# A change to a kernel

A Trainium2 kernel in raw Bass. Each change is traced through the code before it is run; then its result is given, and at the end why.

## The inputs

From the reference program:

~~~python
kernel_name = 'mk_vit_tower_d1_tok_img256_r4_7facf1'
~~~

The reference program's inputs, by name, type and shape:

~~~text
x: float32 [64, 64, 64, 3]
L0_tok_fc0_w: float32 [3, 32]
L0_tok_fc0_b: float32 [32]
L0_tok_sw0: float32 [32, 32, 20, 20]
L0_tok_cw0: float32 [32, 32]
L0_tok_cb0: float32 [32]
L0_tok_sw1: float32 [32, 32, 20, 20]
L0_tok_cw1: float32 [32, 32]
L0_tok_cb1: float32 [32]
L0_tok_sw2: float32 [32, 32, 20, 20]
L0_tok_cw2: float32 [32, 32]
L0_tok_cb2: float32 [32]
L0_tok_sw3: float32 [32, 32, 20, 20]
L0_tok_cw3: float32 [32, 32]
L0_tok_cb3: float32 [32]
L0_tok_fc1_w: float32 [32, 64]
L0_tok_fc1_b: float32 [64]
L0_tok_fc2_w: float32 [64, 1]
L0_tok_fc2_b: float32 [1]
L0_attn_Wq: float32 [64, 64]
L0_attn_bq: float32 [64]
L0_attn_Wk: float32 [64, 64]
L0_attn_bk: float32 [64]
L0_attn_Wv: float32 [64, 64]
L0_attn_bv: float32 [64]
L0_attn_Wo: float32 [64, 64]
L0_attn_bo: float32 [64]
L0_ffn_gate_w: float32 [64, 16]
L0_ffn_gate_b: float32 [16]
L0_ffn_w1: float32 [16, 64, 128]
L0_ffn_b1: float32 [16, 128]
L0_ffn_w2: float32 [16, 128, 64]
L0_ffn_b2: float32 [16, 64]
L0_ffn_gamma: float32 [64]
L0_ffn_beta: float32 [64]
~~~

## The kernel

This version passes the check below. Parts that the changes do not touch are left out, as marked.

~~~python
import numpy as np
import concourse.bass as bass
from concourse import mybir
from contextlib import ExitStack
IMAGES, H, W, C, MODES, LAYERS = 64, 64, 64, 32, 20, 4
GROUPS = 2
GI = IMAGES // GROUPS
Q = 4
QUADS = GI // Q
WL = W // 2
KH4, KHH = 4, MODES // 4
KHP = 32
SPEC = KHH * MODES * 2
MIXN = 10
MIXS = KHH * MODES // MIXN
MF = MIXN * 2 * GI
F1F = 64
TOK, D, E, F = IMAGES * H, 64, 16, 128
CH = 1024
CT = CH // 128
HALF = 512
EXPERT_STEPS = (CH // HALF) * E
STEPS = {"pe": 13, "act": 13, "dve": 62}
PLACE = {"var1": 5, "n1": 7, "k": 8, "sub": 13, "p0": 17, "p": 18, "o": 19, "h2": 20, "var2": 25, "n2_hl": 29,
         "diff": 35, "g": 50, "var3": 57}
EPS = 1e-5
assert GROUPS <= 2
def dft_constants():
    k, w, h = np.arange(MODES), np.arange(W), np.arange(H)
    ang_w = 2 * np.pi * np.outer(w, k) / W
    ang_h = 2 * np.pi * np.outer(h, k) / H
    cw, sw, chh, shh = np.cos(ang_w), np.sin(ang_w), np.cos(ang_h), np.sin(ang_h)
    fh = np.zeros((2, H, 2, 2, KHP))
    ih = np.zeros((2, 2, KHP, 2, H))
    for a in range(2):
        fh[a, :, a, 0, :MODES], fh[a, :, a, 1, :MODES] = chh, -shh
        ih[a, 0, :MODES, a, :], ih[a, 1, :MODES, a, :] = chh.T, -shh.T
    fw = np.zeros((2, 2, WL, MODES, 2))
    iw = np.zeros((2 * MODES, 2, 2, WL))
    twice = np.where(k == 0, 1.0, 2.0)[:, None]
    for a in range(2):
        c, s = cw[a * WL:(a + 1) * WL], sw[a * WL:(a + 1) * WL]
        fw[a, 0, :, :, 0], fw[a, 1, :, :, 0] = c, s
        fw[a, 0, :, :, 1], fw[a, 1, :, :, 1] = -s, c
        iw[0::2, a, 0], iw[1::2, a, 0] = twice * c.T, -twice * s.T
        iw[0::2, a, 1], iw[1::2, a, 1] = twice * s.T, twice * c.T
    iw3 = np.concatenate([iw.reshape(40, 128)] * 3 + [np.zeros((8, 128))])
    row = np.arange(128)[:, None]
    parts = [fh.reshape(128, 128), ih.reshape(128, 128), iw3, np.eye(128), fw.reshape(128, 40), row // 40 == 2, row // 40 < 2]
    return (np.concatenate(parts, 1) * np.array([0.125] * 384 + [1.0] * 128 + [0.125] * 40 + [1.0] * 2)).astype(np.float32)
def token_tower(nc, x_rows, x_cols, dft, mix_w, conv_w, conv_b, fc0_w, fc0_spec, fc1_w, fc1_b, fc2_w, fc2_b, h_dram):
    f32, f32r = mybir.dt.float32, mybir.dt.float32r
    ALU, ACT, AX = mybir.AluOpType, mybir.ActivationFunctionType, mybir.AxisListType
    ds = bass.ds
    with ExitStack() as ctx:
        def sb(name, shape, dt=f32):
            return ctx.enter_context(nc.sbuf_tensor(name, shape, dt))
        def sem(name):
            return ctx.enter_context(nc.semaphore(name))
# ... lines 60 to 63 left out
        b_cur = sb("b_cur", [128, 1024])
        conv_cur = sb("conv_cur", [128, 128])
        stage_t = sb("stage_t", [128, KHH, 3, 40], f32r)
        pix_h = sb("pix_h", [128, 1024], f32r)
        pix_l = sb("pix_l", [128, 1024], f32r)
        fwd_hh = sb("fwd_hh", [128, 128], f32r)
        fwd_hl = sb("fwd_hl", [128, 128], f32r)
        y_sb = sb("y_sb", [128, KHP, C])
        u_sb = sb("u_sb", [128, 8, C, 4])
        tt_sb = sb("tt_sb", [120, MODES, C], f32r)
        inv_w3 = sb("inv_w3", [120, 128], f32r)
        consts = sb("consts", [128, 554])
        fwd_h, inv_h, inv_w = consts[:, 0:128], consts[:, 128:256], consts[0:120, 256:384]
        in_low, in_high = consts[0:120, 552:553], consts[0:120, 553:554]
# ... lines 78 to 81 left out
        fc1_sb = sb("fc1_sb", [128, 2, 128])
        fc1b_sb = sb("fc1b_sb", [128, 1])
        fc2_sb = sb("fc2_sb", [128, 4, 8])
        fc2b_sb = sb("fc2b_sb", [8, 1])
        h_row = sb("h_row", [128, 2, 512])
        b_last = y_sb[:, :, :].rearrange("p a b -> p (a b)")
        g_sb = sb("g_sb", [128, 2, 512])
        stage_f = [b_cur, h_row[:, :, :].rearrange("p a b -> p (a b)")]
        x_a = [s[:, 0:Q * 96] for s in stage_f]
# ... lines 91 to 96 left out
        ps = ctx.enter_context(nc.psum_tensor("ps", [128, 8, 512], f32))
        x_ps, y_ps, u_ps, t_ps = ps[:, 0:2], ps[:, 2:4], ps[:, 4:6], ps[:, 6:8]
        s_ps = ps[:, 2, 0:SPEC]
        yx_ps, sx_ps = ps[:, 2, 0:Q * 96], ps[0:3 * MODES, 3, 0:Q * 40]
        h_ps = ps[0:8, 7, :]
        ld_const = sem("ld_const")
        init_done, inv_w_cut = sem("init_done"), sem("inv_w_cut")
        ld_x = [sem(f"ld_x{u}") for u in range(2)]
        ld_mix = [sem(f"ld_mix{u}") for u in range(2)]
        pe_x, pe_bt, pe_y, pe_s = sem("pe_x"), sem("pe_bt"), sem("pe_y"), sem("pe_s")
        pe_tt, pe_u, pe_mix, pe_fc1, pe_fc2 = sem("pe_tt"), sem("pe_u"), sem("pe_mix"), sem("pe_fc1"), sem("pe_fc2")
        act_b, act_mix, act_g = sem("act_b"), sem("act_mix"), sem("act_g")
# ... lines 109 to 114 left out
        act_hi, dve_lo, pool_w = sem("act_hi"), sem("dve_lo"), sem("pool_w")
# ... lines 116 to 119 left out
        passed = sem("passed")
        def after(eng, s, n):
            eng.wait_ge(s, n + 1)
        block = ctx.enter_context(nc.Block())
        def image_loop(eng, body):
            body(0, None, 0, True, False)
            with eng.Fori(0, (GI - 2) // 2) as p:
                for k in range(2):
                    body(p * 2 + (1 + k), p * 2 + k, (1 + k) % 2, False, False)
            body(GI - 1, GI - 2, (GI - 1) % 2, False, True)
        NCONST = 7
        def spread(eng, blocks, done, gl, p, u):
            eng.wait_ge(ld_mix[u], (gl * (MIXS // 2) + p) * 16 + 16)
            after(eng, pe_mix, gl * MIXS + p * 2 if isinstance(p, int) and p == 0 else gl * MIXS + p * 2 + u - 1)
            eng.sem_inc(passed, 1)
            for q in blocks:
                rows = slice(q * C, (q + 1) * C)
                last = eng.tensor_copy(mix_slot[u][rows, :, rows], mix_in[u][rows, :, :])
            last.then_inc(done, 1)
        @block.sync
        def _(sp):
            for s in counted:
                sp.sem_inc(s, 1)
            for dst, src in ((consts[:, :], dft), (conv_sb[:, :, :], conv_w),
                             (convb_raw[:, :], conv_b), (fc1_sb[:, :, :], fc1_w), (fc1b_sb[:, :], fc1_b),
                             (fc2_sb[:, :, :], fc2_w), (fc2b_sb[:, :], fc2_b.to_broadcast([8, 1]))):
                sp.dma_start(dst, src).then_inc(ld_const, 16)
            def load_x(q, u, free):
                after(sp, pe_lift, free)
                sp.dma_start(x_a[u], x_rows[ds(q, 1)].rearrange("q p f -> p (q f)")).then_inc(ld_x[u], 16)
                sp.dma_start(x_b[u], x_cols[ds(q, 1)].rearrange("q p f -> p (q f)")).then_inc(ld_x[u], 16)
            def load_mix(s, u, free):
                after(sp, dve_spread, free)
                after(sp, pool_spread, free)
                sp.dma_start(mix_in[u][:, :, :].rearrange("p m o -> p (m o)"),
                             mix_w[ds(s, 1)].rearrange("s p f -> p (s f)")).then_inc(ld_mix[u], 16)
# ... lines 156 to 184 left out
        def _(gp):
            gp.wait_ge(init_done, 3)
            with gp.Fori(0, GROUPS) as g:
                def weights(layer):
                    gl = g * LAYERS + layer
                    after(gp, pool_b, (g * (LAYERS - 1) + layer) * GI)
                    after(gp, pe_x, gl * GI)
                    gp.sem_inc(passed, 1)
                    gp.tensor_copy(conv_cur[:, :], conv_sb[:, ds(layer, 1), :].rearrange("p a b -> p (a b)")).then_inc(pool_w, 1)
                    after(gp, pool_w, gl + 1)
                    for u in range(2):
# ... lines 196 to 200 left out
                with gp.Fori(0, LAYERS - 1) as layer:
                    weights(layer)
                    gp.sem_inc(passed, 1)
                    with gp.Fori(0, GI) as i:
                        after(gp, act_b, (g * LAYERS + layer) * GI + i + 1)
                        gp.sem_inc(passed, 1)
                        gp.tensor_copy(stored_b[:, ds(i, 1), :].rearrange("p a b -> p (a b)"), b_cur[:, :]).then_inc(pool_b, 1)
                weights(LAYERS - 1)
        @block.tensor
        def _(pe):
            mm = pe.matmul
            pe.wait_ge(ld_const, 16 * NCONST)
            pe.wait_ge(init_done, 3)
            pe.wait_ge(inv_w_cut, 6)
            def transpose_pixels(v, f):
                after(pe, act_b, v + 1)
                for b in range(8):
                    last = pe.transpose(t_ps[:, b // 4, (b % 4) * 128:(b % 4 + 1) * 128], b_cur[:, b * 128:(b + 1) * 128], ident)
                last.then_inc(pe_bt, 1)
            def forward_h(f):
                after(pe, dve_s, f)
                after(pe, act_hi, f + 1)
                for a in range(2):
                    mm(y_ps[:, a, :], fwd_hh[:, :], pix_h[:, a * 512:(a + 1) * 512], start=True, stop=False)
                    mm(y_ps[:, a, :], fwd_hl[:, :], pix_h[:, a * 512:(a + 1) * 512], start=False, stop=False)
                after(pe, dve_lo, f + 1)
                for a in range(2):
                    last = mm(y_ps[:, a, :], fwd_hh[:, :], pix_l[:, a * 512:(a + 1) * 512], start=False, stop=True)
                last.then_inc(pe_y, 1)
            def forward_w(f):
                after(pe, dve_y, f + 1)
                y = y_sb[:, :, :].rearrange("p k c -> p (k c)")
                for k in range(KHH):
                    last = mm(s_ps[:, k * 40:(k + 1) * 40], y[:, k * 128:(k + 1) * 128], fwd_w, start=True, stop=True)
                last.then_inc(pe_s, 1)
            def transpose_spec(v, f_before):
                after(pe, dve_t, v + 1)
                after(pe, act_hi, f_before)
                after(pe, dve_lo, f_before)
                pe.sem_inc(passed, 1)
                for k in range(KHH):
                    last = pe.transpose(t_ps[0:120, k // 4, (k % 4) * 128:(k % 4 + 1) * 128],
                                        stage_t[:, k, :, :].rearrange("p a b -> p (a b)").bitcast(f32), ident)
                last.then_inc(pe_tt, 1)
            def inverse_w(v):
                after(pe, dve_tt, v + 1)
                after(pe, dve_u, v)
                t = tt_sb[:, :, :].rearrange("p k o -> p (k o)")
                mm(u_ps[:, 0, :], inv_w3[:, :], t[:, 0:512], start=True, stop=True)
                mm(u_ps[:, 1, 0:128], inv_w3[:, :], t[:, 512:640], start=True, stop=True).then_inc(pe_u, 1)
            def convolve(v, i):
                after(pe, act_b, v)
                for a in range(2):
                    mm(x_ps[:, a, :], conv_cur[:, :], stored_b[:, ds(i, 1), a * 512:(a + 1) * 512].rearrange("p a b -> p (a b)"),
                       start=True, stop=False, skip_group_check=True)
            def inverse_h(v):
                after(pe, dve_u, v + 1)
                for b in range(8):
                    last = mm(x_ps[:, b // 4, (b % 4) * 128:(b % 4 + 1) * 128], u_sb[:, b, :, :].rearrange("p o w -> p (o w)"), inv_h,
                              start=False, stop=b % 4 == 3, skip_group_check=True)
                last.then_inc(pe_x, 1)
            def mix(g, layer):
                gl = g * LAYERS + layer
                after(pe, dve_s, (g * (LAYERS - 1) + layer) * GI)
                after(pe, dve_lift, (g + 1) * QUADS)
                after(pe, act_b, (g * LAYERS + layer) * GI)
                after(pe, act_hi, (g * (LAYERS - 1) + layer) * GI)
                after(pe, dve_lo, (g * (LAYERS - 1) + layer) * GI)
                after(pe, pool_w, gl + 1)
                after(pe, act_b0, (g + 1) * QUADS * 8)
                pe.sem_inc(passed, 1)
                with pe.Fori(0, MIXS // 2) as p:
                    for u, dst in ((0, (x_ps, y_ps)), (1, (t_ps, u_ps))):
                        done = gl * (MIXS // 2) + p
                        after(pe, dve_spread, gl * MIXS + p * 2 + u + 1)
                        after(pe, pool_spread, gl * MIXS + p * 2 + u + 1)
                        after(pe, (dve_mix, act_mix)[u], done)
                        for m in range(MIXN):
                            src = spec[:, ds((p * 2 + u) * MIXN + m, 1), :, :].rearrange("p a r i -> p (a r i)")
                            for k in range(2):
                                o = dst[k][0:64].rearrange("p a b -> p (a b)")[:, m * 2 * GI:(m + 1) * 2 * GI]
                                last = mm(o, mix_slot[u][:, m, k * 64:(k + 1) * 64], src, start=True, stop=True)
                        last.then_inc(pe_mix, 1)
                done = (gl + 1) * (MIXS // 2)
                after(pe, dve_mix, done)
                after(pe, act_mix, done)
            with pe.Fori(0, GROUPS) as g:
# ... lines 288 to 290 left out
                def quad(q, loads, u):
                    pe.wait_ge(ld_x[u], loads)
                    pe.sem_inc(passed, 1)
                    mm(yx_ps, fwd_h, x_a[u], start=True, stop=True).then_inc(pe_yx, 1)
                    def fc0(b):
                        after(pe, act_b0, q * 8 + max(b - 1, 0))
                        pe.sem_inc(passed, 1)
                        mm(x_ps[:, b % 2, :], fc0_sb[:, b * 128:(b + 1) * 128], x_b[u], start=True, stop=True).then_inc(pe_b0, 1)
                    for b in range(4):
                        fc0(b)
# ... lines 301 to 319 left out
                with pe.Fori(0, LAYERS - 1) as layer:
                    mix(g, layer)
                    v0, f0 = (g * LAYERS + layer) * GI, (g * (LAYERS - 1) + layer) * GI
                    after(pe, pool_b, f0)
                    convolve(v0, 0)
                    transpose_spec(v0, f0)
                    inverse_w(v0)
                    def layer_pass(i, prev, u, first, last):
                        v, f = v0 + i, f0 + i
                        inverse_h(v)
                        if not first:
                            forward_h(f0 + prev)
                        if not last:
                            transpose_spec(v + 1, f)
                            convolve(v + 1, i + 1)
                            inverse_w(v + 1)
                        transpose_pixels(v, f)
                        if not first:
                            forward_w(f0 + prev)
                    image_loop(pe, layer_pass)
                    forward_h(f0 + GI - 1)
                    forward_w(f0 + GI - 1)
                mix(g, LAYERS - 1)
                v0 = (g * LAYERS + LAYERS - 1) * GI
                f_all = (g + 1) * (LAYERS - 1) * GI
                after(pe, pool_b, f_all)
                convolve(v0, 0)
                transpose_spec(v0, f_all)
                inverse_w(v0)
                def fc1(m, c, b):
                    if c >= 2:
                        after(pe, act_g, m * 4 + c - 1)
                    mm(y_ps[:, c % 2, :], fc1_sb[:, c % 2, :], b[:, (c // 2) * 512:(c // 2 + 1) * 512],
                       start=True, stop=True).then_inc(pe_fc1, 1)
                def fc2(m, c):
                    after(pe, act_g, m * 4 + c + 1)
                    mm(h_ps, fc2_sb[:, c, :], g_sb[:, c % 2, :], start=c == 0, stop=c == 3).then_inc(pe_fc2, 1)
                def last_pass(i, prev, u, first, last):
                    v = v0 + i
                    inverse_h(v)
                    if not first:
                        m, b = g * GI + prev, (b_cur, b_last)[1 - u]
                        fc1(m, 0, b)
                        fc1(m, 1, b)
                    if not last:
                        after(pe, dve_h, g * GI + (0 if first else prev))
                        transpose_spec(v + 1, f_all)
                        convolve(v + 1, i + 1)
                        inverse_w(v + 1)
                    if not first:
                        if last:
                            after(pe, dve_h, m)
                        fc2(m, 0)
                        fc1(m, 2, b)
                        fc2(m, 1)
                        fc1(m, 3, b)
                    if not first:
                        fc2(m, 2)
                        fc2(m, 3)
                image_loop(pe, last_pass)
                m, b = g * GI + GI - 1, (b_cur, b_last)[(GI - 1) % 2]
                after(pe, act_b, v0 + GI)
                fc1(m, 0, b)
                fc1(m, 1, b)
                after(pe, dve_h, m)
                fc2(m, 0)
                fc1(m, 2, b)
                fc2(m, 1)
                fc1(m, 3, b)
                fc2(m, 2)
                fc2(m, 3)
                after(pe, dve_h, g * GI + GI)
        @block.scalar
        def _(act):
            x_f = x_ps.rearrange("p a b -> p (a b)")
            t_f = t_ps.rearrange("p a b -> p (a b)")
            def gelu(v, dst):
                after(act, pe_x, v + 1)
                act.activation(dst, x_f, ACT.Gelu).then_inc(act_b, 1)
            with act.Fori(0, GROUPS) as g:
                with act.Fori(0, QUADS) as q:
                    for b in range(8):
                        after(act, pe_b0, (g * QUADS + q) * 8 + b + 1)
                        act.activation(stored_b[:, ds(q * Q, Q), b * 128:(b + 1) * 128],
                                       x_ps[:, b % 2, :].rearrange("p (i f) -> p i f", i=Q), ACT.Copy).then_inc(act_b0, 1)
                def mix_evac(layer):
                    with act.Fori(0, MIXS // 2) as p:
                        gl = g * LAYERS + layer
                        after(act, pe_mix, gl * MIXS + p * 2 + 2)
                        for k, src in enumerate((t_ps, u_ps)):
                            dst = spec[k * 64:(k + 1) * 64, ds((p * 2 + 1) * MIXN, MIXN), :, :].rearrange("p m r i -> p (m r i)")
                            last = act.activation(dst, src[0:64].rearrange("p a b -> p (a b)")[:, 0:MF], ACT.Copy)
                        last.then_inc(act_mix, 1)
                with act.Fori(0, LAYERS - 1) as layer:
                    mix_evac(layer)
                    def layer_pass(i, prev, u, first, last):
                        f = (g * (LAYERS - 1) + layer) * GI + i
                        after(act, pe_bt, f)
                        after(act, pool_b, f)
                        gelu((g * LAYERS + layer) * GI + i, b_cur[:, :])
                        after(act, pe_bt, f + 1)
                        after(act, pe_y, f)
                        act.activation(pix_h[:, :], t_f, ACT.Copy).then_inc(act_hi, 1)
                    image_loop(act, layer_pass)
                mix_evac(LAYERS - 1)
                after(act, pe_bt, (g + 1) * (LAYERS - 1) * GI)
                after(act, pool_b, (g + 1) * (LAYERS - 1) * GI)
                after(act, pe_s, (g + 1) * (LAYERS - 1) * GI)
                def head(m):
                    for c in range(4):
                        after(act, pe_fc1, m * 4 + c + 1)
                        after(act, pe_fc2, m * 4 + c - 1 if c >= 2 else m * 4)
                        act.activation(g_sb[:, c % 2, :], y_ps[:, c % 2, :], ACT.Gelu, bias=fc1b_sb[:, :]).then_inc(act_g, 1)
                def last_pass(i, prev, u, first, last):
                    gelu((g * LAYERS + LAYERS - 1) * GI + i, b_cur[:, :] if u == 0 else b_last)
                    if not first:
                        head(g * GI + prev)
                image_loop(act, last_pass)
                head(g * GI + GI - 1)
        @block.vector
        def _(dve):
            dve.memset(u_ps, 0.0).then_inc(init_done, 1)
            dve.wait_ge(ld_const, 16 * NCONST)
            dve.tensor_scalar(convb_sb[:, :], convb_raw[:, :], float(H * W) ** 0.5, None, ALU.mult).then_inc(dve_cb, 1)
            after(dve, dve_cb, 1)
            for u in range(2):
                dve.memset(mix_slot[u][:, :, :], 0.0).then_inc(init_done, 1)
            dve.wait_ge(init_done, 3)
            rounded, rest, low = (spec[0:120, 2 * k:2 * k + 2, :, :].rearrange("p a b c -> p (a b c)") for k in range(3))
            rounded = rounded.bitcast(f32r)
            dve.tensor_copy(rounded, inv_w).then_inc(inv_w_cut, 1)
            dve.wait_ge(inv_w_cut, 1)
            dve.tensor_tensor(rest, inv_w, rounded.bitcast(f32), ALU.subtract).then_inc(inv_w_cut, 1)
            dve.wait_ge(inv_w_cut, 2)
            dve.tensor_scalar(low, rest, in_low, None, ALU.mult).then_inc(inv_w_cut, 1)
            dve.wait_ge(inv_w_cut, 3)
            dve.scalar_tensor_tensor(inv_w3[:, :], rounded.bitcast(f32), in_high, low, ALU.mult, ALU.add).then_inc(inv_w_cut, 1)
            dve.wait_ge(inv_w_cut, 4)
            dve.tensor_copy(fwd_hh[:, :], fwd_h).then_inc(inv_w_cut, 1)
            dve.wait_ge(inv_w_cut, 5)
            dve.tensor_tensor(fwd_hl[:, :], fwd_h, fwd_hh[:, :].bitcast(f32), ALU.subtract).then_inc(inv_w_cut, 1)
            def stage_spec(v, i):
                after(dve, pe_tt, v)
                src = spec[:, :, :, ds(i, 1)].rearrange("p (a k) r c -> p a (k r c)", a=KHH)
                for part in (0, 2):
                    dve.tensor_copy(stage_t[:, :, part, :], src).then_inc(dve_high, 1)
                after(dve, dve_high, 2 * v + 2)
                dve.tensor_tensor(stage_t[:, :, 1, :], src, stage_t[:, :, 0, :].bitcast(f32), ALU.subtract).then_inc(dve_t, 1)
            def copy_tt(v):
                after(dve, pe_tt, v + 1)
                after(dve, pe_u, v)
                dve.tensor_copy(tt_sb[:, :, :].rearrange("p k o -> p (k o)"),
                                t_ps[0:120].rearrange("p a b -> p (a b)")[:, 0:640]).then_inc(dve_tt, 1)
            def turn_u(v, n):
                after(dve, pe_u, v + 1)
                after(dve, pe_x, n)
                src = u_ps.rearrange("p a (k o) -> p o (a k)", o=C)
                dve.transpose(u_sb[:, :, :, :].rearrange("p b o w -> p o b w"), src).then_inc(dve_u, 1)
            def split_pixels(f):
                after(dve, act_hi, f + 1)
                after(dve, pe_y, f)
                dve.tensor_tensor(pix_l[:, :], t_ps.rearrange("p a b -> p (a b)"), pix_h[:, :].bitcast(f32),
                                  ALU.subtract).then_inc(dve_lo, 1)
            def turn_y(f):
                after(dve, pe_y, f + 1)
                after(dve, pe_s, f)
                src = y_ps.rearrange("p a (b c w) -> p c (a b) w", b=4, w=4)
                dve.transpose(y_sb[:, :, :].rearrange("p k c -> p c k"), src).then_inc(dve_y, 1)
            def keep_spec(f, i):
                after(dve, pe_s, f + 1)
                dve.tensor_copy(spec[:, :, :, ds(i, 1)].rearrange("p a b c -> p (a b c)"), s_ps).then_inc(dve_s, 1)
            with dve.Fori(0, GROUPS) as g:
                for rows, cols, v in ((slice(0, 97), slice(0, Q * 40), 0.0), (slice(96, 97), slice(0, Q * 40, 40), float(H * W) ** 0.5)):
                    dve.memset(sx_sb[rows, cols], v).then_inc(dve_bias, 1)
                    dve.wait_ge(dve_bias, g * 2 + (1 if v == 0.0 else 2))
                dve.sem_inc(passed, 1)
                for u in range(2):
                    spread(dve, range(3), dve_spread, g * LAYERS, 0, u)
                with dve.Fori(0, QUADS) as p:
# ... lines 499 to 513 left out
                    last.then_inc(dve_lift, 1)
                def mix_evac(layer):
                    gl = g * LAYERS + layer
                    def keep(p):
                        after(dve, pe_mix, gl * MIXS + p * 2 + 1)
                        for k, src in enumerate((x_ps, y_ps)):
                            dst = spec[k * 64:(k + 1) * 64, ds((p * 2) * MIXN, MIXN), :, :].rearrange("p m r i -> p (m r i)")
                            last = dve.tensor_copy(dst, src[0:64].rearrange("p a b -> p (a b)")[:, 0:MF])
                        last.then_inc(dve_mix, 1)
                    with dve.Fori(0, MIXS // 2 - 1) as p:
                        spread(dve, range(3), dve_spread, gl, p + 1, 0)
                        keep(p)
                        spread(dve, range(3), dve_spread, gl, p + 1, 1)
                    keep(MIXS // 2 - 1)
                    after(dve, dve_mix, (gl + 1) * (MIXS // 2))
                    mode0 = spec[0:C, 0, 0, :]
                    dve.tensor_tensor(mode0, mode0, convb_sb[:, ds(layer, 1)].to_broadcast([C, GI]), ALU.add).then_inc(dve_cb, 1)
                    after(dve, dve_cb, gl + 2)
                    after(dve, act_mix, (gl + 1) * (MIXS // 2))
                with dve.Fori(0, LAYERS - 1) as layer:
# ... lines 534 to 537 left out
                    turn_u(v0, v0)
                    def layer_pass(i, prev, u, first, last):
                        if not first:
                            split_pixels(f0 + prev)
                        if not last:
                            stage_spec(v0 + i + 1, i + 1)
                        if not first:
                            turn_y(f0 + prev)
                        if not last:
                            copy_tt(v0 + i + 1)
                            turn_u(v0 + i + 1, v0 + i + 1)
                        else:
                            for k in range(2):
                                spread(dve, range(3), dve_spread, g * LAYERS + layer + 1, 0, k)
                        if not first:
                            keep_spec(f0 + prev, prev)
                    image_loop(dve, layer_pass)
                    split_pixels(f0 + GI - 1)
                    turn_y(f0 + GI - 1)
                    keep_spec(f0 + GI - 1, GI - 1)
                mix_evac(LAYERS - 1)
# ... lines 559 to 562 left out
                def keep_h(m, u):
                    after(dve, pe_fc2, (m + 1) * 4)
                    after(dve, st_h[u], (m - u) * 8)
                    dve.tensor_scalar(h_row[0:8, u, :], h_ps, fc2b_sb[:, :], None, ALU.add).then_inc(dve_h, 1)
                def last_pass(i, prev, u, first, last):
                    if not last:
                        stage_spec(v0 + i + 1, i + 1)
                        copy_tt(v0 + i + 1)
                        turn_u(v0 + i + 1, v0 + i + 1)
                    if not first:
                        keep_h(g * GI + prev, 1 - u)
                image_loop(dve, last_pass)
                keep_h(g * GI + GI - 1, (GI - 1) % 2)
def attention_and_experts(nc, h_dram, attn_w, moe_w1, moe_b1, moe_w2, moe_b2, gate_w, gate_b, selector, eye,
                          column_order, ln_gb, out):
    f32, f32r, u32 = mybir.dt.float32, mybir.dt.float32r, mybir.dt.uint32
    ALU, ACT, AX = mybir.AluOpType, mybir.ActivationFunctionType, mybir.AxisListType
    ds = bass.ds
    with ExitStack() as ctx:
        def sb(name, shape, dt=f32):
            return ctx.enter_context(nc.sbuf_tensor(name, shape, dt))
        def sem(name):
            return ctx.enter_context(nc.semaphore(name))
# ... lines 586 to 638 left out
        bank = ctx.enter_context(nc.psum_tensor("bank", [128, 8, 512], f32))
# ... lines 640 to 647 left out
        NATTN, NMOE = 4, 7
# ... lines 649 to 651 left out
        UP_BANK, GATE_BANK = (0, 1, 6), (2, 3, 7)
        HT = CT // 2
        TILES = [range(s * HT, (s + 1) * HT) for s in range(2)]
        PART = [slice(s * HT, (s + 1) * HT) for s in range(2)]
        COLS = [slice(s * HALF, (s + 1) * HALF) for s in range(2)]
        def whole(t):
            names = " ".join("abc"[:len(t.shape) - 1])
            return t[tuple([slice(None)] * len(t.shape))].rearrange(f"p {names} -> p ({names})") if len(t.shape) > 2 else t[:, :]
        @block.sync
        def _(sp):
            for s in counted:
                sp.sem_inc(s, 1)
            def load(c):
                sp.dma_start(h_in[:, :].rearrange("w (b h) -> w b h", h=H),
                             h_dram[ds(c * (CH // H), CH // H)].rearrange("b w h -> w b h")).then_inc(ld_tok, 16)
            out_rows = out.rearrange("b h w -> (b h) w").rearrange("(c t p) w -> c p t w", t=CT, p=128)
            load(0)
            for dst, src in ((ident[:, :], eye), (order[:, :], column_order), (attn_sb[:, :], attn_w),
                             (gb_sb[:, :, :], ln_gb.rearrange("(o a) d -> o a d", o=1).to_broadcast([128, 2, D]))):
                sp.dma_start(dst, src).then_inc(ld_attn, 16)
            for dst, src in moe_loads:
                sp.dma_start(whole(dst), src).then_inc(ld_moe, 16)
            def store(c):
                for s in range(2):
                    sp.wait_ge(t_dve[s], STEPS["dve"] * (c + 1))
                sp.dma_start(out_rows[ds(c, 1)].rearrange("c p t w -> p (c t) w"), tok_o[:, :, :]).then_inc(st_out, 16)
# ... lines 678 to 685 left out
        def _(gp):
            gp.iota(iota_u[:, :], pattern=[[1, E]], base=0, channel_multiplier=0).then_inc(tail_init, 1)
            gp.wait_ge(ld_moe, 16 * NMOE)
            gp.tensor_copy(whole(sel), whole(sel_raw)).then_inc(weights_cut, 1)
            gp.tensor_copy(b2_hl[:, 0, :], b2_raw[:, :]).then_inc(weights_cut, 1)
            gp.tensor_copy(whole(w1_h), whole(w1_raw)).then_inc(weights_cut, 1)
            gp.tensor_copy(w2_hl[:, :, 0, :], w2_raw[:, :, :]).then_inc(weights_cut, 1)
            gp.wait_ge(weights_cut, 4)
            gp.tensor_tensor(b2_hl[:, 1, :], b2_raw[:, :], b2_hl[:, 0, :].bitcast(f32), ALU.subtract).then_inc(weights_cut, 1)
            gp.tensor_tensor(whole(w1_l), whole(w1_raw), whole(w1_h).bitcast(f32), ALU.subtract).then_inc(weights_cut, 1)
            gp.tensor_tensor(w2_hl[:, :, 1, :], w2_raw[:, :, :], w2_hl[:, :, 0, :].bitcast(f32),
                             ALU.subtract).then_inc(weights_cut, 1)
# ... lines 698 to 703 left out
                def when(s, k, total):
                    pe.wait_ge(s, c * total + k)
                nd, na, steps = STEPS["dve"], STEPS["act"], EXPERT_STEPS
                def cols(t):
                    return slice(t % HT * 128, (t % HT + 1) * 128)
                def tok(t):
                    return slice(t * 128, (t + 1) * 128)
# ... lines 711 to 792 left out
                def down(k):
                    half, e = k // E, k % E
                    z = bank[:, 4 + half, :]
                    if e == 0:
                        mm(z, b2_hl[:, :, :].rearrange("p a d -> p (a d)"), gate_t[:, half * HALF:(half + 1) * HALF],
                           start=True, stop=False)
                    w2 = w2_hl[:, e, :, :].rearrange("p a d -> p (a d)")
                    pe.wait_ge(high_done, c * steps + k + 1)
                    mm(z, w2, gated_h[k % 3][:, :], start=False, stop=False)
                    pe.wait_ge(low_done, c * steps + k + 1)
                    mm(z, w2, gated_l[k % 3][:, :], start=False, stop=e == E - 1).then_inc(down_done, 1)
# ... lines 804 to 819 left out
                def when(s, k, total):
                    act.wait_ge(s, c * total + k)
                npe, nd, steps = STEPS["pe"], STEPS["dve"], EXPERT_STEPS
                def flat(v):
                    return v.rearrange("p a b -> p (a b)")
                def root(name):
                    for s in range(2):
                        when(t_dve[s], PLACE[name], nd)
                        act.activation(stat[:, 4, PART[s]], stat[:, 3, PART[s]], ACT.Sqrt).then_inc(t_act[s], 1)
                def copy(dst, src, step):
                    for s in range(2):
                        when(t_pe[s], step, npe)
                        act.activation(dst(s), src(s), ACT.Copy).then_inc(t_act[s], 1)
# ... lines 833 to 848 left out
                def rectify(k):
                    act.wait_ge(up_done, c * steps + k + 1)
                    if k >= 3:
                        act.wait_ge(gated_done, c * steps + k - 2)
                    act.activation(relu[k % 3][:, :], bank[:, UP_BANK[k % 3], :], ACT.Relu,
                                   bias=b1_sb[:, k % E:k % E + 1]).then_inc(relu_done, 1)
                def high(k):
                    act.wait_ge(gated_done, c * steps + k + 1)
                    if k >= 3:
                        act.wait_ge(down_done, c * steps + k - 2)
                    act.activation(gated_h[k % 3][:, :], gated[k % 3][:, :], ACT.Copy).then_inc(high_done, 1)
# ... lines 860 to 880 left out
                def settled(s):
                    dve.wait_ge(t_dve[s], c * nd + count[s])
                def done(s, ins, name=None):
                    count[s] += 1
                    assert name is None or PLACE[name] == count[s], (name, count)
                    ins.then_inc(t_dve[s], 1)
                def when(s, k, total):
                    dve.wait_ge(s, c * total + k)
                def row(s, k):
                    return stat[:, k, PART[s]]
                def wide(v, n=D):
                    return v.unsqueeze(2).to_broadcast([128, HT, n])
                def tiles(s, b):
                    return bank[:, b + s, 0:HT * D].rearrange("p (t d) -> p t d", t=HT)
# ... lines 895 to 1012 left out
                def weigh(k):
                    dve.wait_ge(relu_done, c * steps + k + 1)
                    if k >= 3:
                        dve.wait_ge(high_done, c * steps + k - 2)
                        dve.wait_ge(low_done, c * steps + k - 2)
                    dve.tensor_tensor(gated[k % 3][:, :], relu[k % 3][:, :], bank[:, GATE_BANK[k % 3], :],
                                      ALU.mult).then_inc(gated_done, 1)
                def low(k):
                    dve.wait_ge(high_done, c * steps + k + 1)
                    if k >= 3:
                        dve.wait_ge(down_done, c * steps + k - 2)
                    dve.tensor_tensor(gated_l[k % 3][:, :], gated[k % 3][:, :], gated_h[k % 3][:, :].bitcast(f32),
                                      ALU.subtract).then_inc(low_done, 1)
# ... lines 1026 to 1030 left out
                def z(s):
                    return bank[:, s, :].rearrange("p (t a d) -> p t a d", t=HT, a=2)
# ... lines 1033 to 1052 left out
def kernel(**inputs):
# ... lines 1054 to 1082 left out
    fc1 = _np.zeros((C, 4, 2, 2, F1F), f)
# ... lines 1084 to 1091 left out
    def below(w, b):
        return _np.concatenate([w, b.reshape(1, -1)], 0)
# ... lines 1094 to 1099 left out
    sel = _np.tile(_np.eye(E, dtype=f), (2, 1))[:, :, None].repeat(128, 2).reshape(2 * E, E * 128)
# ... lines 1101 to 1112 left out
    for name, v in arrays.items():
        v = _np.ascontiguousarray(v)
        feed[f"in_{name}"] = v
        args.append(nc.dram_tensor(f"in_{name}", v.shape, _mybir.dt.from_np(v.dtype), kind="ExternalInput").ap())
    out = nc.dram_tensor("out_h", (IMAGES, H, W), _mybir.dt.float32, kind="ExternalOutput").ap()
    h_dram = nc.dram_tensor("h_tokens", (IMAGES, H, W), _mybir.dt.float32, kind="Internal").ap()
# ... lines 1119 to 1123 left out
~~~

## The check

Each version is built for the chip and then run in the instruction-level simulator with its race detector on. The run must end, and the outputs must be finite and agree with the reference within bounds. A version can fail by a data race, a semaphore race, a deadlock, NaN or inf, wrong values, a read of memory that it has not written, or a refusal by the build. The simulator fills memory that was never written with NaN and refuses most reads of bytes that still belong to an earlier tile.

## Change 1, to the kernel above

~~~diff
--- before.py
+++ after.py
@@ -5,6 +5,7 @@
 IMAGES, H, W, C, MODES, LAYERS = 64, 64, 64, 32, 20, 4
 GROUPS = 2
 GI = IMAGES // GROUPS
+UNROLL = 6
 Q = 4
 QUADS = GI // Q
 WL = W // 2
@@ -25,6 +26,7 @@
          "diff": 35, "g": 50, "var3": 57}
 EPS = 1e-5
 assert GROUPS <= 2
+assert (GI - 2) % UNROLL == 0 and UNROLL % 2 == 0
 def dft_constants():
     k, w, h = np.arange(MODES), np.arange(W), np.arange(H)
     ang_w = 2 * np.pi * np.outer(w, k) / W
@@ -84,7 +86,8 @@
         fc2_sb = sb("fc2_sb", [128, 4, 8])
         fc2b_sb = sb("fc2b_sb", [8, 1])
         h_row = sb("h_row", [128, 2, 512])
-        b_last = y_sb[:, :, :].rearrange("p a b -> p (a b)")
+        fc1_h = sb("fc1_h", [128, 2, 128], f32r)
+        fc1_l = sb("fc1_l", [128, 2, 128], f32r)
         g_sb = sb("g_sb", [128, 2, 512])
         stage_f = [b_cur, h_row[:, :, :].rearrange("p a b -> p (a b)")]
         x_a = [s[:, 0:Q * 96] for s in stage_f]
@@ -100,7 +103,7 @@
         yx_ps, sx_ps = ps[:, 2, 0:Q * 96], ps[0:3 * MODES, 3, 0:Q * 40]
         h_ps = ps[0:8, 7, :]
         ld_const = sem("ld_const")
-        init_done, inv_w_cut = sem("init_done"), sem("inv_w_cut")
+        init_done, weights_split = sem("init_done"), sem("weights_split")
         ld_x = [sem(f"ld_x{u}") for u in range(2)]
         ld_mix = [sem(f"ld_mix{u}") for u in range(2)]
         pe_x, pe_bt, pe_y, pe_s = sem("pe_x"), sem("pe_bt"), sem("pe_y"), sem("pe_s")
@@ -123,9 +126,9 @@
         block = ctx.enter_context(nc.Block())
         def image_loop(eng, body):
             body(0, None, 0, True, False)
-            with eng.Fori(0, (GI - 2) // 2) as p:
-                for k in range(2):
-                    body(p * 2 + (1 + k), p * 2 + k, (1 + k) % 2, False, False)
+            with eng.Fori(0, (GI - 2) // UNROLL) as p:
+                for k in range(UNROLL):
+                    body(p * UNROLL + (1 + k), p * UNROLL + k, (1 + k) % 2, False, False)
             body(GI - 1, GI - 2, (GI - 1) % 2, False, True)
         NCONST = 7
         def spread(eng, blocks, done, gl, p, u):
@@ -211,19 +214,19 @@
             mm = pe.matmul
             pe.wait_ge(ld_const, 16 * NCONST)
             pe.wait_ge(init_done, 3)
-            pe.wait_ge(inv_w_cut, 6)
+            pe.wait_ge(weights_split, 8)
             def transpose_pixels(v, f):
                 after(pe, act_b, v + 1)
                 for b in range(8):
                     last = pe.transpose(t_ps[:, b // 4, (b % 4) * 128:(b % 4 + 1) * 128], b_cur[:, b * 128:(b + 1) * 128], ident)
                 last.then_inc(pe_bt, 1)
-            def forward_h(f):
+            def forward_h(v, f):
                 after(pe, dve_s, f)
-                after(pe, act_hi, f + 1)
+                after(pe, act_hi, v + 1)
                 for a in range(2):
                     mm(y_ps[:, a, :], fwd_hh[:, :], pix_h[:, a * 512:(a + 1) * 512], start=True, stop=False)
                     mm(y_ps[:, a, :], fwd_hl[:, :], pix_h[:, a * 512:(a + 1) * 512], start=False, stop=False)
-                after(pe, dve_lo, f + 1)
+                after(pe, dve_lo, v + 1)
                 for a in range(2):
                     last = mm(y_ps[:, a, :], fwd_hh[:, :], pix_l[:, a * 512:(a + 1) * 512], start=False, stop=True)
                 last.then_inc(pe_y, 1)
@@ -233,10 +236,10 @@
                 for k in range(KHH):
                     last = mm(s_ps[:, k * 40:(k + 1) * 40], y[:, k * 128:(k + 1) * 128], fwd_w, start=True, stop=True)
                 last.then_inc(pe_s, 1)
-            def transpose_spec(v, f_before):
+            def transpose_spec(v, before):
                 after(pe, dve_t, v + 1)
-                after(pe, act_hi, f_before)
-                after(pe, dve_lo, f_before)
+                after(pe, act_hi, before)
+                after(pe, dve_lo, before)
                 pe.sem_inc(passed, 1)
                 for k in range(KHH):
                     last = pe.transpose(t_ps[0:120, k // 4, (k % 4) * 128:(k % 4 + 1) * 128],
@@ -264,8 +267,8 @@
                 after(pe, dve_s, (g * (LAYERS - 1) + layer) * GI)
                 after(pe, dve_lift, (g + 1) * QUADS)
                 after(pe, act_b, (g * LAYERS + layer) * GI)
-                after(pe, act_hi, (g * (LAYERS - 1) + layer) * GI)
-                after(pe, dve_lo, (g * (LAYERS - 1) + layer) * GI)
+                after(pe, act_hi, (g * LAYERS + layer) * GI)
+                after(pe, dve_lo, (g * LAYERS + layer) * GI)
                 after(pe, pool_w, gl + 1)
                 after(pe, act_b0, (g + 1) * QUADS * 8)
                 pe.sem_inc(passed, 1)
@@ -322,35 +325,39 @@
                     v0, f0 = (g * LAYERS + layer) * GI, (g * (LAYERS - 1) + layer) * GI
                     after(pe, pool_b, f0)
                     convolve(v0, 0)
-                    transpose_spec(v0, f0)
+                    transpose_spec(v0, v0)
                     inverse_w(v0)
                     def layer_pass(i, prev, u, first, last):
                         v, f = v0 + i, f0 + i
                         inverse_h(v)
                         if not first:
-                            forward_h(f0 + prev)
+                            forward_h(v0 + prev, f0 + prev)
                         if not last:
-                            transpose_spec(v + 1, f)
+                            transpose_spec(v + 1, v)
                             convolve(v + 1, i + 1)
                             inverse_w(v + 1)
                         transpose_pixels(v, f)
                         if not first:
                             forward_w(f0 + prev)
                     image_loop(pe, layer_pass)
-                    forward_h(f0 + GI - 1)
+                    forward_h(v0 + GI - 1, f0 + GI - 1)
                     forward_w(f0 + GI - 1)
                 mix(g, LAYERS - 1)
                 v0 = (g * LAYERS + LAYERS - 1) * GI
                 f_all = (g + 1) * (LAYERS - 1) * GI
                 after(pe, pool_b, f_all)
                 convolve(v0, 0)
-                transpose_spec(v0, f_all)
+                transpose_spec(v0, v0)
                 inverse_w(v0)
-                def fc1(m, c, b):
+                def fc1(m, c):
                     if c >= 2:
                         after(pe, act_g, m * 4 + c - 1)
-                    mm(y_ps[:, c % 2, :], fc1_sb[:, c % 2, :], b[:, (c // 2) * 512:(c // 2 + 1) * 512],
-                       start=True, stop=True).then_inc(pe_fc1, 1)
+                    half = slice((c // 2) * 512, (c // 2 + 1) * 512)
+                    mm(y_ps[:, c % 2, :], fc1_h[:, c % 2, :], pix_h[:, half], start=True, stop=False)
+                    mm(y_ps[:, c % 2, :], fc1_l[:, c % 2, :], pix_h[:, half], start=False, stop=False)
+                    if c == 0:
+                        after(pe, dve_lo, v0 - g * GI + m + 1)
+                    mm(y_ps[:, c % 2, :], fc1_h[:, c % 2, :], pix_l[:, half], start=False, stop=True).then_inc(pe_fc1, 1)
                 def fc2(m, c):
                     after(pe, act_g, m * 4 + c + 1)
                     mm(h_ps, fc2_sb[:, c, :], g_sb[:, c % 2, :], start=c == 0, stop=c == 3).then_inc(pe_fc2, 1)
@@ -358,34 +365,35 @@
                     v = v0 + i
                     inverse_h(v)
                     if not first:
-                        m, b = g * GI + prev, (b_cur, b_last)[1 - u]
-                        fc1(m, 0, b)
-                        fc1(m, 1, b)
+                        m = g * GI + prev
+                        after(pe, act_hi, v0 + prev + 1)
+                        fc1(m, 0)
+                        fc1(m, 1)
                     if not last:
                         after(pe, dve_h, g * GI + (0 if first else prev))
-                        transpose_spec(v + 1, f_all)
+                        transpose_spec(v + 1, v0)
                         convolve(v + 1, i + 1)
                         inverse_w(v + 1)
                     if not first:
                         if last:
                             after(pe, dve_h, m)
                         fc2(m, 0)
-                        fc1(m, 2, b)
+                        fc1(m, 2)
                         fc2(m, 1)
-                        fc1(m, 3, b)
+                        fc1(m, 3)
                     if not first:
                         fc2(m, 2)
                         fc2(m, 3)
                 image_loop(pe, last_pass)
-                m, b = g * GI + GI - 1, (b_cur, b_last)[(GI - 1) % 2]
-                after(pe, act_b, v0 + GI)
-                fc1(m, 0, b)
-                fc1(m, 1, b)
+                m = g * GI + GI - 1
+                after(pe, act_hi, v0 + GI)
+                fc1(m, 0)
+                fc1(m, 1)
                 after(pe, dve_h, m)
                 fc2(m, 0)
-                fc1(m, 2, b)
+                fc1(m, 2)
                 fc2(m, 1)
-                fc1(m, 3, b)
+                fc1(m, 3)
                 fc2(m, 2)
                 fc2(m, 3)
                 after(pe, dve_h, g * GI + GI)
@@ -424,16 +432,20 @@
                 mix_evac(LAYERS - 1)
                 after(act, pe_bt, (g + 1) * (LAYERS - 1) * GI)
                 after(act, pool_b, (g + 1) * (LAYERS - 1) * GI)
-                after(act, pe_s, (g + 1) * (LAYERS - 1) * GI)
+                after(act, pe_y, (g + 1) * (LAYERS - 1) * GI)
                 def head(m):
                     for c in range(4):
                         after(act, pe_fc1, m * 4 + c + 1)
                         after(act, pe_fc2, m * 4 + c - 1 if c >= 2 else m * 4)
                         act.activation(g_sb[:, c % 2, :], y_ps[:, c % 2, :], ACT.Gelu, bias=fc1b_sb[:, :]).then_inc(act_g, 1)
                 def last_pass(i, prev, u, first, last):
-                    gelu((g * LAYERS + LAYERS - 1) * GI + i, b_cur[:, :] if u == 0 else b_last)
+                    v = (g * LAYERS + LAYERS - 1) * GI + i
+                    after(act, dve_lo, v)
+                    gelu(v, b_cur[:, :])
                     if not first:
                         head(g * GI + prev)
+                    after(act, act_b, v + 1)
+                    act.activation(pix_h[:, :], b_cur[:, :], ACT.Copy).then_inc(act_hi, 1)
                 image_loop(act, last_pass)
                 head(g * GI + GI - 1)
         @block.vector
@@ -447,17 +459,21 @@
             dve.wait_ge(init_done, 3)
             rounded, rest, low = (spec[0:120, 2 * k:2 * k + 2, :, :].rearrange("p a b c -> p (a b c)") for k in range(3))
             rounded = rounded.bitcast(f32r)
-            dve.tensor_copy(rounded, inv_w).then_inc(inv_w_cut, 1)
-            dve.wait_ge(inv_w_cut, 1)
-            dve.tensor_tensor(rest, inv_w, rounded.bitcast(f32), ALU.subtract).then_inc(inv_w_cut, 1)
-            dve.wait_ge(inv_w_cut, 2)
-            dve.tensor_scalar(low, rest, in_low, None, ALU.mult).then_inc(inv_w_cut, 1)
-            dve.wait_ge(inv_w_cut, 3)
-            dve.scalar_tensor_tensor(inv_w3[:, :], rounded.bitcast(f32), in_high, low, ALU.mult, ALU.add).then_inc(inv_w_cut, 1)
-            dve.wait_ge(inv_w_cut, 4)
-            dve.tensor_copy(fwd_hh[:, :], fwd_h).then_inc(inv_w_cut, 1)
-            dve.wait_ge(inv_w_cut, 5)
-            dve.tensor_tensor(fwd_hl[:, :], fwd_h, fwd_hh[:, :].bitcast(f32), ALU.subtract).then_inc(inv_w_cut, 1)
+            dve.tensor_copy(rounded, inv_w).then_inc(weights_split, 1)
+            dve.wait_ge(weights_split, 1)
+            dve.tensor_tensor(rest, inv_w, rounded.bitcast(f32), ALU.subtract).then_inc(weights_split, 1)
+            dve.wait_ge(weights_split, 2)
+            dve.tensor_scalar(low, rest, in_low, None, ALU.mult).then_inc(weights_split, 1)
+            dve.wait_ge(weights_split, 3)
+            dve.scalar_tensor_tensor(inv_w3[:, :], rounded.bitcast(f32), in_high, low, ALU.mult, ALU.add).then_inc(weights_split, 1)
+            dve.wait_ge(weights_split, 4)
+            dve.tensor_copy(fwd_hh[:, :], fwd_h).then_inc(weights_split, 1)
+            dve.wait_ge(weights_split, 5)
+            dve.tensor_tensor(fwd_hl[:, :], fwd_h, fwd_hh[:, :].bitcast(f32), ALU.subtract).then_inc(weights_split, 1)
+            dve.tensor_copy(fc1_h[:, :, :], fc1_sb[:, :, :]).then_inc(weights_split, 1)
+            dve.wait_ge(weights_split, 7)
+            dve.tensor_tensor(fc1_l[:, :, :], fc1_sb[:, :, :], fc1_h[:, :, :].bitcast(f32), ALU.subtract).then_inc(weights_split, 1)
+            t_f = t_ps.rearrange("p a b -> p (a b)")
             def stage_spec(v, i):
                 after(dve, pe_tt, v)
                 src = spec[:, :, :, ds(i, 1)].rearrange("p (a k) r c -> p a (k r c)", a=KHH)
@@ -475,11 +491,10 @@
                 after(dve, pe_x, n)
                 src = u_ps.rearrange("p a (k o) -> p o (a k)", o=C)
                 dve.transpose(u_sb[:, :, :, :].rearrange("p b o w -> p o b w"), src).then_inc(dve_u, 1)
-            def split_pixels(f):
-                after(dve, act_hi, f + 1)
-                after(dve, pe_y, f)
-                dve.tensor_tensor(pix_l[:, :], t_ps.rearrange("p a b -> p (a b)"), pix_h[:, :].bitcast(f32),
-                                  ALU.subtract).then_inc(dve_lo, 1)
+            def split_pixels(v, src, s, n):
+                after(dve, act_hi, v + 1)
+                after(dve, s, n)
+                dve.tensor_tensor(pix_l[:, :], src, pix_h[:, :].bitcast(f32), ALU.subtract).then_inc(dve_lo, 1)
             def turn_y(f):
                 after(dve, pe_y, f + 1)
                 after(dve, pe_s, f)
@@ -538,7 +553,7 @@
                     turn_u(v0, v0)
                     def layer_pass(i, prev, u, first, last):
                         if not first:
-                            split_pixels(f0 + prev)
+                            split_pixels(v0 + prev, t_f, pe_y, f0 + prev)
                         if not last:
                             stage_spec(v0 + i + 1, i + 1)
                         if not first:
@@ -552,7 +567,7 @@
                         if not first:
                             keep_spec(f0 + prev, prev)
                     image_loop(dve, layer_pass)
-                    split_pixels(f0 + GI - 1)
+                    split_pixels(v0 + GI - 1, t_f, pe_y, f0 + GI - 1)
                     turn_y(f0 + GI - 1)
                     keep_spec(f0 + GI - 1, GI - 1)
                 mix_evac(LAYERS - 1)
@@ -569,6 +584,7 @@
                         stage_spec(v0 + i + 1, i + 1)
                         copy_tt(v0 + i + 1)
                         turn_u(v0 + i + 1, v0 + i + 1)
+                    split_pixels(v0 + i, b_cur[:, :], pe_fc1, (g * GI + i) * 4)
                     if not first:
                         keep_h(g * GI + prev, 1 - u)
                 image_loop(dve, last_pass)
~~~

### Trace

1. The diff in order.
   - `UNROLL = 6` and its assert.
   - `b_last` (an alias of `y_sb`) goes; `fc1_h` and `fc1_l` are added as f32r.
   - `inv_w_cut` becomes `weights_split`, counting to 8.
   - `image_loop` runs six bodies per trip.
   - `forward_h`, `transpose_spec` and `mix` count `act_hi`/`dve_lo` by v instead of f.
   - `fc1` makes three matmuls from `pix_h`/`pix_l` into `y_ps`. `last_pass` and the tail on PE wait on `act_hi`.
   - ACT `last_pass` writes `b_cur`, then `pix_h`. Its preceding `pe_s` wait becomes `pe_y`.
   - DVE adds the fc1 split, generalises `split_pixels`, and calls it in `last_pass`.

2. Loop: GI = 32, so 30 // 6 = 5 trips. Trip 0 gives i = 1..6, trip 2 gives 13..18, trip 4 gives 25..30, with prev = i − 1. The peeled bodies are 0 and 31. The parity of p*6+1+k is (1+k) % 2, the value passed as u. The assert holds (30 % 6 = 0, 6 even). No index is lost.

3. Weight split: increments are rounded 1, rest 2, low 3, `inv_w3` 4, `fwd_hh` 5, `fwd_hl` 6, `fc1_h` 7, `fc1_l` 8. Could `fc1_l` read an unfinished `fc1_h`? `fc1_h` has no wait in front, but it shares no data with `fwd_hl`. `dve.wait_ge(weights_split, 7)` needs both increments, since only seven exist by then. `fc1_sb` is loaded before `ld_const` reaches 16*7, on which DVE waits. PE waits for 8, so both halves are written before use.

4. Operands: `fc1_h[:, c % 2, :]` is 128×128 f32r, and the moving `pix_h[:, half]` is 128×512 f32r, the same kinds as `fwd_hh` with `pix_h`. All are written through f32r outputs. The result is 512 fp32, one bank. The sum hi·hi + lo·hi + hi·lo keeps the product near fp32. The three matmuls run start True, False, False into one bank; the other bank's group lies elsewhere, so no `first_mm` clears this one, which the Trainium skill's PSUM page states to be per bank and quadrant.

5. Space: the two new tensors take 1024 B each per partition. The declarations of `stored_b`, `spec` and the mix buffers are left out, so no total can be formed.

6. Counts by v: `act_hi` and `dve_lo` now grow by 32 in every layer, the last included. Group 0 enters its last layer with 96 = v0, and leaves with 128. Group 1, layer 0 has v0 = 4*32 = 128, and its last layer has v0 = 224 = 128 + 96. `mix` waits for (g*LAYERS+layer)*GI, which matches. In `layer_pass`, `transpose_spec(v + 1, v)` waits for v increments, that is, image i − 1 split, as with f before. In the last layer it waits for v0, enough because the last layer's splits read `b_cur`, not `t_ps`. `pe_y`, `pe_s`, `dve_s` and `pe_bt` keep f, since they still move in three layers only.

7. `b_cur` in the last layer, now a single buffer. Does `gelu` of image i overwrite it under a reader? Readers of image i − 1 are ACT's copy and DVE's split. `after(act, dve_lo, v)` needs split i − 1, which itself waited `act_hi` for the copy. At i = 0 the earlier readers are PE transposes and the pool copy, closed by `pe_bt` and `pool_b`. The copy reads `b_cur` after `after(act, act_b, v + 1)`, so this same-engine read has its semaphore.

8. `pix_h` overwrite: ACT's copy for image i comes after `head(prev)`, whose c = 3 wait needs `pe_fc1` at m*4+4, hence all matmuls of prev. Split prev was covered by `dve_lo`. At i = 0, `after(act, pe_y, (g + 1) * (LAYERS - 1) * GI)` covers layer 2's `forward_h`, which is why the swapped wait suffices; `y_sb` is no longer written here, so `pe_s` has nothing left to guard.

9. `pix_l` overwrite: split i waits `pe_fc1` at (g*GI+i)*4, all four of image i − 1. At i = 0, DVE's last `turn_y` already waited `pe_y` for the whole of layer 2. PE reads `pix_l` only after `dve_lo` at v0 − g*GI + m + 1 = v0 + prev + 1; the c = 1, 2, 3 matmuls follow on the same queue.

10. Group boundary: group 1, layer 0, image 0 writes `pix_h` with `pe_y` at 96, already old. Can fc1 of group 0, image 31 still read it? ACT also waits `pe_bt` at f + 1, incremented by transposes issued behind that fc1; the Trainium skill states that matmuls complete in program order. `b_cur`'s `gelu` there waits a `pe_x` from inverse_h, behind fc1's `dve_lo` wait for the last split. The x loads into `b_cur` for group 1 depend on SP lines that are left out.

11. Deadlock in the last layer. Pass 0: ACT needs `dve_lo` 96, present; `gelu(0)` lets PE run `convolve(1)`, and DVE reaches split 0 after `turn_u(1)`, whose `inverse_w(1)` does not wait on split 0. Pass 1: PE runs `inverse_h(1)`, waits `act_hi` 97 and `dve_lo` 97, both from pass 0, then fc1 c = 0, 1. DVE's `copy_tt(2)` waits `transpose_spec(2)`, which needs these, `dve_h` 0 and the `dve_t` of `stage_spec(2)`, which stands ahead of `copy_tt(2)` on DVE. ACT's `head(0)` frees fc1 c = 2, 3, then copies image 1; DVE split 1 waits that copy and `pe_fc1` 4, then `keep_h(0)` follows.

12. Middle, i = 14: PE waits `dve_h` at prev = 13, that is `keep_h(12)`, in DVE pass 13 after split 13. Split 13 needs ACT pass 13, whose `head(12)` needs PE pass 13 only. No edge points forward to pass 14. Last, i = 31: `after(pe, dve_h, m)` with m = 30 needs `keep_h(29)` of pass 30. After the loop, fc1 waits `act_hi` v0+32 and split 31, which needs `pe_fc1` 31*4 from PE pass 31; then `dve_h` 31 is `keep_h(30)`, behind split 31. The chain ends.

13. PSUM: `y_ps` bank reuse within fc1 still waits `act_g` m*4+c−1. c = 0, 1 of the next image follow fc2 c = 2, 3, which waited those `act_g` counts. DVE's new split touches SBUF only, with both inputs at partition 0, so the skill's two-quadrant hang does not arise.

14. Weighing: no printed line gives a fault. The riskiest new access is the single `b_cur` overwritten by each last-layer `gelu`, closed by `after(act, dve_lo, v)`. What remains open is SBUF space and the unprinted SP loads. The forecast is a pass.

Verdict before the run: it passes the check (chance of passing: 84 in 100).

### Result

The version was refused by the build.

~~~text
negative_wait: it waits on a semaphore against a negative constant, or a register that may be negative, for which a chip waits for ever: leave such a wait out: ['PE_tmp_1858', 'PE_tmp_1946', 'PE_tmp_2034', 'PE_tmp_2122', 'PE_tmp_2210', 'PE_tmp_2298', 'PE_tmp_2390', 'PE_tmp_2431']
loaded_wait: it waits on a semaphore against a value that is loaded from memory and that nothing bounds; a chip waits for ever on a negative one: load it with value_load(min_val=, max_val=), which asserts them, or wait against max(value, 0): ['PE_tmp_1858', 'PE_tmp_1946', 'PE_tmp_2034', 'PE_tmp_2122', 'PE_tmp_2210', 'PE_tmp_2298', 'PE_tmp_2390', 'PE_tmp_2431']
~~~

## Trying a fix

Both messages, negative_wait and loaded_wait, list the same eight PE registers. `fc1` with c == 0 is built eight times: six bodies of the unrolled trip, the peeled last body, and the tail. Only there does the change add `after(pe, dve_lo, v0 - g * GI + m + 1)`, which subtracts one loop-register expression from another. The true value is never negative: with m = g*GI + prev it is v0 + prev + 1. The check likely bounds each term apart and loses that g*GI cancels, so it sees a possibly negative, unbounded count. A repair can form the same count from sums alone. v0 - g*GI is (g + 1)*(LAYERS - 1)*GI, which is `f_all`: 96 and 192. One line in `fc1` mends all eight; no other printed new wait subtracts a register.

~~~diff
--- before.py
+++ after.py
@@ -357,5 +357,5 @@
                     mm(y_ps[:, c % 2, :], fc1_l[:, c % 2, :], pix_h[:, half], start=False, stop=False)
                     if c == 0:
-                        after(pe, dve_lo, v0 - g * GI + m + 1)
+                        after(pe, dve_lo, f_all + m + 1)
                     mm(y_ps[:, c % 2, :], fc1_h[:, c % 2, :], pix_l[:, half], start=False, stop=True).then_inc(pe_fc1, 1)
                 def fc2(m, c):
~~~

The count is unchanged: group 0 gives 96 + prev + 1, group 1 gives 192 + 32 + prev + 1 = 224 + prev + 1, as split `prev` supplies. All terms are now non-negative sums, so the eight refusals should go. The patch adds no wait and no space. What it may uncover is a race of the group 1 loads into `b_cur`, whose SP lines are left out, with the last image's copy and split. A pass is likelier. Chance of passing: 81 in 100.

The patched version passed the check.

The run confirms that the refused wait was the fault and that the sum form is accepted; no race on `b_cur` showed, and that forecast rested on left-out SP lines. The patched version was not run on a chip. The patch only rewrites the target in a form that the build accepts: `f_all + m + 1` is the same count, and the refused expression was never negative in value, so the program's waits do the same as before. It adds no order and gives up no overlap or part of the change. How the build bounds each term stays a guess.

## Why change 1 failed

The rule that decides the case is in the messages: the build refuses a wait against a register that may be negative, or against a loaded value that nothing bounds. It judges the target as written, and a real value that is never negative does not help. With the one that `after` adds, the smallest targets here are 98 in group 0 and 226 in group 1. Before the change `fc1` had no `dve_lo` wait, and its one wait subtracted only a constant, at `c >= 2`.

On a chip. The build refuses this version, so no program exists and nothing reaches a chip.

The trace in hindsight. Step 9 met the line and passed it. It wrote "`dve_lo` at v0 − g*GI + m + 1 = v0 + prev + 1", doing by hand a cancellation that the build could not be assumed to do. The conclusion on synchronisation holds, and the patched version keeps that target. What was not asked is whether the expression, as written over loop registers, is provably non-negative for the build.

The printed code gave the hint: this is the only new wait that subtracts a multiple of `g`. The new targets near it, `v0 + prev + 1` and `(g * GI + i) * 4`, only add.

Step 4 tested the operands of the new matmuls, but no step tested the form of the wait targets, and so step 14's "no printed line gives a fault" is false: the refused wait is printed in the diff. The counts in steps 6 and 9 hold.

To carry over. When a change computes a semaphore target from loop registers, check that the expression as written cannot look negative to the build; a subtracted register term may be refused even where the algebra cancels it.
